# A change to a kernel

A Trainium2 kernel in raw Bass for eight cores. Each change is traced through the code before it is run; then its result is given, and at the end why.

## The inputs

From the reference program:

~~~python
kernel_name = 'mk_seq_preln_d1_jaxref_2048_1e8b78'
def setup_inputs(seed: int = 0):
    np.random.seed(seed)
    _w = jnp.asarray
    def _L0_attn_setup():
        import jax, jax.numpy as jnp
        import numpy as np
        B, S, D, H, DK, DL, DR = (2, 2048, 2048, 16, 128, 512, 64)
        EPS = 1e-06
        def _rmsnorm(x, w):
            return x * jax.lax.rsqrt(jnp.mean(x * x, axis=-1, keepdims=True) + EPS) * w
        def _rope_tables(seq_len, d):
            quarter = d // 4
            freq = (1.0 / 10000.0) ** jnp.linspace(0.0, 1.0, quarter, dtype=jnp.float32)
            freq = jnp.concatenate([freq, jnp.zeros((quarter,), jnp.float32)])
            theta = jnp.arange(seq_len, dtype=jnp.float32)[:, None] * freq[None, :]
            return (jnp.cos(theta), jnp.sin(theta))
        def _apply_rope(x, cos, sin):
            half = x.shape[-1] // 2
            x1, x2 = (x[..., :half], x[..., half:])
            c = cos[None, None, :, :]
            s = sin[None, None, :, :]
            y1 = x1 * c + x2 * s
            y2 = -x1 * s + x2 * c
            return jnp.concatenate([y1, y2], axis=-1)
        key = jax.random.key(seed)
        ks = jax.random.split(key, 9)
        w = lambda k, sh: jax.random.normal(k, sh, jnp.float32) * 0.02
        return {'x': jax.random.normal(ks[0], (B, S, D), jnp.float32), 'wq': w(ks[1], (D, H * DK)), 'w_kv_down': w(ks[2], (D, DL)), 'w_k_rope': w(ks[3], (DL, H * DR)), 'w_k_nope': w(ks[4], (DL, H * (DK - DR))), 'wv': w(ks[5], (DL, H * DK)), 'wo': w(ks[6], (H * DK, D)), 'q_norm_w': jnp.ones((DK,), jnp.float32), 'k_norm_w': jnp.ones((DK,), jnp.float32)}
    _L0_attn_in = _L0_attn_setup()
    def _L0_ffn_setup():
        import jax, jax.numpy as jnp
        import numpy as np
        D_MODEL = 2048
        D_FF = 8192
        BATCH = 4
        SEQ = 2048
        MAX_EXP = 4
        NUM_BITS = 8
        C_CHUNKS = 2
        SCALE = 0.1
        def _pow2_ternary(key, out_dim, in_dim, max_exp):
            k1, k2 = jax.random.split(key)
            t = jax.random.randint(k1, (out_dim, in_dim), -1, 2).astype(jnp.float32)
            e = jax.random.randint(k2, (out_dim, in_dim), 0, max_exp + 1).astype(jnp.float32)
            return t * jnp.exp2(-e)
        def _lookup_act(h):
            total_bits = NUM_BITS * C_CHUNKS
            qmax = 2 ** (total_bits - 1) - 1
            qmin = -2 ** (total_bits - 1)
            q = jnp.clip(jnp.round(h / SCALE), qmin, qmax)
            return jax.nn.gelu(q * SCALE)
        key = jax.random.key(seed)
        kx, k1, k2 = jax.random.split(key, 3)
        x = jax.random.normal(kx, (BATCH, SEQ, D_MODEL), dtype=jnp.float32)
        W1 = _pow2_ternary(k1, D_FF, D_MODEL, MAX_EXP)
        W2 = _pow2_ternary(k2, D_MODEL, D_FF, MAX_EXP)
        return {'x': x, 'W1': W1, 'W2': W2}
    _L0_ffn_in = _L0_ffn_setup()
    _d = {
        "L0_attn_x": _L0_attn_in["x"],
        "L0_attn_wq": _L0_attn_in["wq"],
        "L0_attn_w_kv_down": _L0_attn_in["w_kv_down"],
        "L0_attn_w_k_rope": _L0_attn_in["w_k_rope"],
        "L0_attn_w_k_nope": _L0_attn_in["w_k_nope"],
        "L0_attn_wv": _L0_attn_in["wv"],
        "L0_attn_wo": _L0_attn_in["wo"],
        "L0_attn_q_norm_w": _L0_attn_in["q_norm_w"],
        "L0_attn_k_norm_w": _L0_attn_in["k_norm_w"],
        "L0_ffn_W1": _L0_ffn_in["W1"],
        "L0_ffn_W2": _L0_ffn_in["W2"],
    }
    _x0 = _d["L0_attn_x"]
    _d["L0_attn_x"] = jax.random.normal(jax.random.fold_in(jax.random.key(seed), 1), (8, 2048, 2048), dtype=_x0.dtype)
    del _x0
    return _d
~~~

## The kernel

This version passes the check below. Parts that the changes do not touch are left out, as marked.

~~~python
import contextlib
import numpy as np
import concourse.bass as bass
import concourse.mybir as mybir
from concourse.alu_op_type import AluOpType as OP
from concourse.bass_utils import run_bass_kernel_spmd
F32 = mybir.dt.float32
BF16 = mybir.dt.bfloat16
AF = mybir.ActivationFunctionType
AX = mybir.AxisListType.X
S, D, H, DK, DL, DFF = 2048, 2048, 16, 128, 512, 8192
M32 = float(np.float32(1.5 * 2 ** 23))
M64 = float(1.5 * 2 ** 52)
PI_LO = float(np.nextafter(np.float32(np.pi), np.float32(0.0)))
INV_2PI = float(np.float32(1.0 / (2.0 * np.pi)))
C2PI_HI = 6.28125
C2PI_LO = float(2.0 * np.pi - 6.28125)
EXP_ROOM = 75.0
PERM = list(range(0, 16)) + list(range(32, 48)) + list(range(16, 32)) + list(range(48, 128))
FREQ = [float(f) for f in
        np.float32(1.0 / 10000.0) ** np.linspace(0.0, 1.0, 16, dtype=np.float32)]
BASE = 16512
R2 = BASE
R1 = R2 + 65536
R34 = R1 + 65792
MISC = R34 + 65536
def steps():
    out = []
    for g in range(4):
        for qb in range(4):
            for hh in range(4):
                for kt in range(4 * qb + 4):
                    out.append((g, qb, hh, kt))
    return out
STEPS = steps()
NPAIR = 320
NIT = 646
UNIT_END = [n for n, (g, qb, hh, kt) in enumerate(STEPS) if kt == 4 * qb + 3]
def unit_of(n):
    g, qb, hh, kt = STEPS[n]
    return g * 16 + qb * 4 + hh
def diag_of(n):
    g, qb, hh, kt = STEPS[n]
    return kt - 4 * qb
DIAG_UPTO = [sum(1 for q in range(p + 1) if diag_of(2 * q) >= 0) for p in range(NPAIR)]
COL0 = [256 if diag_of(2 * p) == 2 else 0 for p in range(NPAIR)]
def out_bank(h):
    return 4 + h % 3
def kb_of(i):
    if i < 6:
        return (-26, -22, -18, -14, -6, -2)[i]
    if i < 8:
        return 2 + 6 * (i - 6)
    if i < 16:
        return 16 + 8 * (i - 8)
    return 80 + 9 * (i - 16)
def k_at(i, first, second, third, fourth=None):
    if i < 6:
        return kb_of(i) + first
    if i < 8:
        return kb_of(i) + second
    return kb_of(i) + (third if i < 16 or fourth is None else fourth)
KB = {kb_of(i): i for i in range(64)}
V_AT = {k_at(i, 2, 4, 5): i for i in range(64)}
VE_AT = {k_at(i, 3, 5, 6): i for i in range(64)}
RED_AT = {k_at(i, 3, 6, 7): i for i in range(64)}
NORM_AT = {k_at(i, 6, 9, 11): i for i in range(64)}
def k_tr(i):
    return k_at(i, 8, 12, 15, 16)
IT0 = -28
QKV0 = 57
def its_of(n):
    return range(IT0 + 4 * (n - QKV0), IT0 + 4 * (n - QKV0) + 4)
TSEQ = sorted([(k_tr(i), 0, i) for i in range(64)] +
              [(UNIT_END[u] + 8, 1, u) for u in range(64)])
TIDX = {(kind, i): e for e, (it, kind, i) in enumerate(TSEQ)}
TAT = {}
for _e, (_it, _kind, _i) in enumerate(TSEQ):
    TAT.setdefault(_it, []).append((_kind, _i))
ORDER7 = sorted([(it, 0, "K", i) for it, i in KB.items()] + [(it, 1, "V", i) for it, i in V_AT.items()] +
                [(k_tr(i), 2, "T", i) for i in range(6, 64)])
LAST7 = {ORDER7[e][2:]: ORDER7[e - 1][2:] for e in range(1, len(ORDER7))}
QSEQ = [(r // 8, 8 * hf + r % 8) for hf in range(2) for r in range(16)] + \
       [(g, tc) for g in (2, 3) for tc in range(16)]
QEND = [max(n for n in range(64) if QSEQ[n][0] == g) for g in range(4)]
TILES = []
# ... lines 87 to 90 left out
TPOS = {x: m for m, x in enumerate(TILES)}
QBANK = [TPOS["q", n] % 4 for n in range(64)]
LBANK = [TPOS["l", i] % 4 for i in range(16)]
LN_TR = {m: m + 2 for m in range(6)} | {9 + 2 * k: 8 + k for k in range(8)}
LN_PREP = {m: m + 3 for m in range(5)} | {6 + 2 * k: 8 + k for k in range(8)}
LN_STAT = {m - 1: c for m, c in LN_PREP.items() if m >= 1}
NPRE, NRING = 4, 12
def w_index(tb, part, k):
    return tb * 128 + part * 64 + k
def a_pos(fc):
    if fc < 16:
        return 32 + fc
    if fc < 48:
        return fc - 16
    return fc
def build_nc():
    nc = bass.Bass("TRN2", target_bir_lowering=False)
    def din(name, shape):
        return nc.dram_tensor(name, shape, F32, kind="ExternalInput").ap()
# ... lines 110 to 121 left out
    out_h = nc.dram_tensor("out", [S, D], F32, kind="ExternalOutput").ap()
    w1b_h = nc.dram_tensor("w1b", [64, 128, 2048], BF16, kind="Internal").ap()
    w2b_h = nc.dram_tensor("w2b", [64, 128, 2048], BF16, kind="Internal").ap()
    x2_h = nc.dram_tensor("x2s", [S, D], F32, kind="Internal").ap()
    def sb(name, shape, dt, off):
        return nc.alloc_sbuf_tensor_at(name, [128] + shape, dt, offset=off).ap()
    qT = sb("qT", [16, 2048], BF16, R2)
    xa = [sb(f"xa{i}", [2048], F32, R2 + 32768 + 8192 * i) for i in range(3)]
# ... lines 130 to 140 left out
    tb_one = sb("tb_one", [4], F32, R2 + 9216)
    ln1T = sb("ln1T", [16, 16, 128], BF16, R1)
    kT = [sb("kT0", [4, 2048], BF16, R1), sb("kT1", [4, 2048], BF16, R1 + 32896)]
    vt = [sb("v0", [16, 4, 129], BF16, R1 + 16384), sb("v1", [16, 4, 129], BF16, R1 + 49280)]
    xd = [sb(f"xd{i}", [2048], F32, R1 + 8192 * i) for i in range(3)]
    lnd = [sb(f"lnd{i}", [2048], BF16, R1 + 24576 + 4096 * i) for i in range(2)]
    act = sb("act", [64, 512], BF16, R1)
    wpre = [sb(f"wpre{i}", [2048], BF16, R1 + 49152 + 4096 * i) for i in range(NPRE)]
    latT = sb("latT", [4, 2048], BF16, R34)
    wkv = sb("wkv", [16, 512], BF16, R34 + 16384)
    wk = sb("wk", [4, 2048], BF16, R34 + 16384)
    wq = [sb("wq0", [16, 512], BF16, R34 + 32768), sb("wq1", [16, 512], BF16, R34 + 49152)]
    wv = sb("wv", [4, 2048], BF16, R34 + 32768)
    wo = [sb("wo0", [16, 512], BF16, R34 + 49152)] + \
         [sb(f"wo{i}", [16, 512], BF16, R34 + 16384 * (i - 1)) for i in range(1, 4)]
    wr = [sb(f"wr{i}", [2048], BF16, R34 + 4096 * i) for i in range(NRING)]
    xr = [sb(f"xr{i}", [512], F32, R34 + 49152 + 2048 * i) for i in range(8)]
    ident = sb("ident", [128], BF16, MISC)
    tri = sb("tri", [128], BF16, MISC + 256)
    ck = sb("ck", [16, 16], F32, MISC + 512)
    sk = sb("sk", [16, 16], F32, MISC + 1536)
    Z = MISC + 2560
    cq = sb("cq", [16, 2, 16], F32, Z)
    sq = sb("sq", [16, 2, 16], F32, Z + 2048)
    pt = [sb(f"pt{i}", [1024], BF16, (Z, Z + 2048, Z + 7168)[i]) for i in range(3)]
    qn = [sb(f"qn{i}", [4, 128], BF16, Z + 4096 + 1024 * i) for i in range(2)]
    avt = [sb(f"avt{i}", [4, 128], BF16, Z + 4096 + 1024 * i) for i in range(2)]
    rt1 = sb("rt1", [4, 2, 16], F32, Z + 6144)
    rt2 = sb("rt2", [4, 2, 16], F32, Z + 6656)
    ktoka = [sb(f"ktoka{i}", [4, 128], BF16, R1 + 32896 + 1024 * i) for i in range(2)]
    ktokb = [sb(f"ktokb{i}", [4, 128], BF16, R34 + 49152 + 1024 * i) for i in range(4)]
    ktok = [ktoka[i % 2] if i < 6 else ktokb[i % 4] for i in range(64)]
    KFREE = [None if i < 2 or 6 <= i < 10 else i - 2 if i < 6 else i - 4 for i in range(64)]
    ksq = sb("ksq", [4, 128], F32, Z + 9216)
    t1 = [sb(f"t1{i}", [512], F32, Z + 2048 * i) for i in range(2)]
    t2 = [sb(f"t2{i}", [512], F32, Z + 4096 + 2048 * i) for i in range(2)]
    V0 = Z + 11264
    sqj = sb("sqj", [4, 128], BF16, V0 + 1056)
    bn = [sb(f"bn{i}", [4, 6], F32, V0 + 0 + 96 * i) for i in range(2)]
    mv = [sb(f"mv{i}", [2], F32, V0 + 192 + 32 * i) for i in range(2)]
    sd = [sb(f"sd{i}", [1], F32, V0 + 256 + 32 * i) for i in range(2)]
    rr = [sb(f"rr{i}", [1], F32, V0 + 320 + 32 * i) for i in range(2)]
    nm = [sb(f"nm{i}", [1], F32, V0 + 384 + 32 * i) for i in range(2)]
    qss = [sb(f"qss{i}", [4], F32, V0 + 448 + 32 * i) for i in range(2)]
    qsd = [sb(f"qsd{i}", [4], F32, V0 + 512 + 32 * i) for i in range(2)]
    qr = [sb(f"qr{i}", [4], F32, V0 + 576 + 32 * i) for i in range(2)]
    kss = [sb(f"kss{i}", [4], F32, V0 + 640 + 32 * i) for i in range(2)]
    krs = [sb(f"krs{i}", [4], F32, V0 + 704 + 32 * i) for i in range(2)]
    rl = sb("rl", [4], F32, V0 + 768)
    kwc = sb("kwc", [1], F32, V0 + 800)
    qwc = sb("qwc", [1], F32, V0 + 832)
    nb = sb("nb", [1], F32, V0 + 864)
    eps1 = sb("eps1", [1], F32, V0 + 896)
    eps2 = sb("eps2", [1], F32, V0 + 928)
    epsq = sb("epsq", [1], F32, V0 + 960)
    half = sb("half", [4], F32, V0 + 992)
    kms = sb("kms", [4], F32, V0 + 1024)
    qwb = sb("qwb", [128], F32, Z + 7168)
    kwb = sb("kwb", [128], F32, Z + 7680)
    qkm = sb("qkm", [2], F32, Z + 8192)
    bnd = sb("bnd", [1], F32, Z + 8224)
    def view(ap, off, dims):
        return bass.AP(ap.tensor, ap.offset + off, [[ap.ap[0][0], 128]] + dims)
    with contextlib.ExitStack() as stk:
        spair = [stk.enter_context(nc.psum_tensor(f"s{i}", [128, 1024], F32))[:, :]
                 for i in range(2)]
        bank = [spair[i // 2][:, 512 * (i % 2):512 * (i % 2) + 512] for i in range(4)] + \
               [stk.enter_context(nc.psum_tensor(f"b{i}", [128, 512], F32))[:, :]
                for i in range(4, 8)]
        bankh = [b.bitcast(BF16) for b in bank]
        def sem(name):
            return stk.enter_context(nc.semaphore(name))
        def sems(name, n):
            return [stk.enter_context(nc.semaphore(f"{name}{i}")) for i in range(n)]
# ... lines 215 to 227 left out
        d_o = sems("d_o", 8)
        s_fill = sem("s_fill")
        s_cst = sem("s_cst")
        s_ang = sem("s_ang")
# ... lines 232 to 254 left out
        s_qn = sem("s_qn")
        s_qro = sem("s_qro")
        s_qT = sem("s_qT")
        s_qE = sem("s_qE")
        s_K = sem("s_K")
        s_V = sem("s_V")
        s_kc = sem("s_kc")
        s_ksq = sem("s_ksq")
        s_kred = sem("s_kred")
        s_kms = sem("s_kms")
        s_krs = sem("s_krs")
        s_kro = sem("s_kro")
        s_vE = sem("s_vE")
        s_T = sem("s_T")
        s_TE = sem("s_TE")
        s_S = sem("s_S")
        s_exp = sem("s_exp")
        s_msk = sem("s_msk")
        s_av = sem("s_av")
        s_avE = sem("s_avE")
        s_wo = sem("s_wo")
        s_woE = sem("s_woE")
        s_w = sem("s_w")
        s_f1a = sem("s_f1a")
        s_f1b = sem("s_f1b")
        s_gel = sem("s_gel")
        s_f2 = sem("s_f2")
        s_f2E = sem("s_f2E")
        def sync_prog(sy):
# ... lines 284 to 286 left out
            for c in range(1, 16):
                if c == 1:
                    sy.wait_ge(d_xa[0], 16)
                elif c == 2:
                    sy.wait_ge(d_xa[1], 16)
                else:
                    sy.wait_ge(s_ln, c - 2)
                sy.dma_start(out=xa[c % 3], in_=x_h[c * 128:(c + 1) * 128, :]
                             ).then_inc(d_xa[c % 3], 16)
            sy.wait_ge(s_av, 480)
            for c in range(3):
                sy.dma_start(out=xd[c], in_=x_h[c * 128:(c + 1) * 128, :]).then_inc(d_xd[c], 16)
            sy.wait_ge(d_c[0], 128)
            sy.wait_ge(s_av, 640)
            for w in range(NPRE):
                sy.dma_start(out=wpre[w], in_=w1b_h[w]).then_inc(d_wp[w], 16)
# ... lines 303 to 335 left out
        def gpsimd_prog(g):
            def load_cast(out, in_, sm):
                g.dma_start(out=out, in_=in_, max_dma_last_dim=8192).then_inc(sm, 16)
            def cast_batch(b):
                if b >= 3:
                    g.wait_ge(d_c[b - 3], 128)
                src, dst, k0 = (w1_h, w1b_h, 8 * b) if b < 8 else (w2_h, w2b_h, 8 * (b - 8))
                for k in range(k0, k0 + 8):
                    g.dma_start(out=dst[k], in_=src[k]).then_inc(d_c[b], 16)
            def load_halves(out, in_, sm):
                for p in range(2):
                    load_cast(out[:, 8 * p:8 * p + 8, :], in_[:, 8 * p:8 * p + 8, :], sm)
            load_halves(wq[0], wq_h[0], d_wq[0])
            g.iota(tb_pos, pattern=[[128, 16]], base=0, channel_multiplier=1,
                   allow_small_or_imprecise_dtypes=True)
            for f in range(16):
                g.memset(tb_fr[:, f:f + 1], FREQ[f])
            g.memset(tb_one, 1.0)
            g.memset(eps1, 1e-5)
            g.memset(eps2, 1e-7)
            g.memset(epsq, 1e-6)
            g.memset(half, -0.5)
            g.memset(ident, 1.0)
            g.memset(tri, 1.0).then_inc(s_fill, 1)
            g.wait_ge(s_fill, 1)
            g.affine_select(ident, ident, pattern=[[-1, 128]], compare_op=OP.is_equal, fill=0.0,
                            base=0, channel_multiplier=1)
            g.affine_select(tri, tri, pattern=[[1, 128]], compare_op=OP.is_ge, fill=0.0,
                            base=0, channel_multiplier=-1).then_inc(s_cst, 1)
            g.wait_ge(d_sm, 64)
            g.memset(qwc[0:32, :], 1.0).then_inc(s_cst, 1)
            g.wait_ge(d_wq[0], 32)
            load_halves(wkv, wkv_h, d_kv)
            g.wait_ge(d_kv, 32)
            load_halves(wq[1], wq_h[1], d_wq[1])
            g.wait_ge(s_ln, 14)
            g.wait_ge(d_xa[0], 16 * 6)
# ... lines 373 to 388 left out
            g.wait_ge(s_Q, 57)
            g.memset(vt[0][:, :, :, 128:129], 1.0).then_inc(s_ones, 1)
            def key_part(it):
                if it - 1 in KB:
                    i = KB[it - 1]
                    g.wait_ge(s_kc, i + 1)
                    if i >= 1:
                        g.wait_ge(s_kred, i)
                    g.tensor_tensor(ksq, ktok[i], ktok[i], OP.mult).then_inc(s_ksq, 1)
                if it - 1 in RED_AT:
                    i = RED_AT[it - 1]
                    g.wait_ge(s_kred, i + 1)
                    g.tensor_scalar(kms, kss[i % 2], 128.0 * 1e-6, None, OP.add).then_inc(s_kms, 1)
                    g.wait_ge(s_kms, i + 1)
                    g.tensor_tensor(krs[i % 2], kms, half, OP.pow).then_inc(s_krs, 1)
            for it in range(IT0, 0):
                key_part(it)
            g.wait_ge(s_Q, 64)
            g.memset(vt[1][:, :, :, 128:129], 1.0).then_inc(s_ones, 1)
            for it in range(0, NIT):
                key_part(it)
                if it % 43 == 20 and 5 + it // 43 < 16:
                    cast_batch(5 + it // 43)
                if it == 522:
                    g.wait_ge(s_T, TIDX[0, 63] + 1)
                    g.wait_ge(s_V, 64)
                    for q in range(4):
                        load_cast(wo[q], wo_h[q], d_wo[q])
        def rope(v, buf, ct, st, tc):
            xv = view(buf, 0, [[128, 4], [16, 2], [1, 16]])
            v.tensor_tensor(rt1, xv, ct, OP.mult)
            v.tensor_tensor(rt2, xv, st, OP.mult)
            v.drain()
            v.tensor_tensor(buf[:, :, 0:16], rt1[:, :, 0, :], rt2[:, :, 1, :], OP.add)
            return v.tensor_tensor(buf[:, :, 16:32], rt1[:, :, 1, :], rt2[:, :, 0, :], OP.subtract)
        def vector_prog(v):
            v.wait_ge(s_cst, 1)
            v.tensor_scalar(tb_one[:, 1:2], tb_one[:, 0:1], M64, -M64, OP.add, OP.add)
            v.tensor_tensor(tb_ang, view(tb_pos, 0, [[1, 16], [0, 16]]),
                            view(tb_fr, 0, [[0, 16], [1, 16]]), OP.mult)
            v.drain()
            ang = view(tb_ang, 0, [[1, 256]])
            v.tensor_scalar(tb_one[:, 2:3], tb_one[:, 1:2], -1.0, 1.0, OP.mult, OP.add)
            v.tensor_scalar(tb_u, ang, INV_2PI, None, OP.mult)
            v.drain()
            v.tensor_scalar(tb_a, tb_u, M32, -M32, OP.add, OP.add)
            v.tensor_scalar(tb_b, tb_u, M64, -M64, OP.add, OP.add)
            v.drain()
            v.scalar_tensor_tensor(tb_k, tb_a, tb_one[:, 2:3], tb_b, OP.mult, OP.add)
            v.drain()
            v.scalar_tensor_tensor(tb_a, tb_k, -C2PI_HI, ang, OP.mult, OP.add)
            v.drain()
            v.scalar_tensor_tensor(tb_b, tb_k, -C2PI_LO, tb_a, OP.mult, OP.add)
            v.drain()
            v.tensor_scalar(tb_r, tb_b, PI_LO, -PI_LO, OP.min, OP.max).then_inc(s_ang, 1)
            def stats(c):
                v.wait_ge(d_xa[c % 3], 16 * (c // 3 + 1))
                for j in range(4):
                    v.bn_stats(bn[c % 2][:, j, :], xa[c % 3][:, 512 * j:512 * j + 512])
                v.drain()
                v.bn_aggr(mv[c % 2], bn[c % 2]).then_inc(s_st, 1)
            def factors(c):
                v.wait_ge(s_sd, c + 1)
                v.reciprocal(rr[c % 2], sd[c % 2])
                v.drain()
                v.scalar_tensor_tensor(nm[c % 2], mv[c % 2][:, 0:1], -1.0, rr[c % 2],
                                       OP.mult, OP.mult).then_inc(s_rn, 1)
            def ln_copy(c):
                v.wait_ge(s_lT, 2 * c + 1)
                v.tensor_copy(view(ln1T, c * 2048, [[1, 1024]]), bankh[6]).then_inc(s_lE, 1)
# ... lines 459 to 474 left out
            def bound_squared():
                v.tensor_tensor(qwb, qwb, qwb, OP.mult)
                v.tensor_tensor(kwb, kwb, kwb, OP.mult)
                v.drain()
                v.tensor_reduce(qkm[:, 0:1], qwb, axis=AX, op=OP.max)
                v.tensor_reduce(qkm[:, 1:2], kwb, axis=AX, op=OP.max)
                v.drain()
                v.tensor_tensor(bnd, qkm[:, 0:1], qkm[:, 1:2], OP.mult).then_inc(s_bnd, 1)
            def exp_bias():
                v.wait_ge(s_bsq, 1)
                v.tensor_scalar(nb, nb, -1.0, EXP_ROOM, OP.mult, OP.add)
                v.drain()
                v.tensor_scalar(nb, nb, 0.0, None, OP.min).then_inc(s_nb, 1)
            def q_post(n):
                g, tc = QSEQ[n]
                v.wait_ge(s_qsd, n + 1)
                v.reciprocal(qr[n % 2], qsd[n % 2])
                v.drain()
                if n >= 2:
                    v.wait_ge(s_qT, n - 1)
                v.tensor_tensor(qn[n % 2], view(bank[QBANK[n]], 0, [[128, 4], [1, 128]]),
                                view(qr[n % 2], 0, [[1, 4], [0, 128]]), OP.mult).then_inc(s_qn, 1)
                v.drain()
                rope(v, qn[n % 2], view(cq, tc * 32, [[0, 4], [16, 2], [1, 16]]),
                     view(sq, tc * 32, [[0, 4], [16, 2], [1, 16]]), tc).then_inc(s_qro, 1)
            def q_copy(n):
                g, tc = QSEQ[n]
                v.wait_ge(s_qT, n + 1)
                v.tensor_scalar(qT[:, 4 * g:4 * g + 4, tc * 128:(tc + 1) * 128],
                                view(bankh[4 + n % 2], 0, [[128, 4], [1, 128]]), qwc, None,
                                OP.mult).then_inc(s_qE, 1)
            def key_part(it):
                if it in VE_AT:
                    i = VE_AT[it]
                    g, kt = i // 16, i % 16
                    if g >= 2 and kt == 0:
                        v.wait_ge(s_av, 160 * (g - 1))
                    v.wait_ge(s_V, i + 1)
                    if i == 0:
                        v.wait_ge(s_Q, 57)
                    if i == 16:
                        v.wait_ge(s_Q, 64)
                    v.tensor_copy(vt[g % 2][:, kt, :, 0:128],
                                  view(bank[7], 0, [[128, 4], [1, 128]])).then_inc(s_vE, 1)
                if it in RED_AT:
                    i = RED_AT[it]
                    v.wait_ge(s_ksq, i + 1)
                    v.tensor_reduce(kss[i % 2], ksq, axis=AX, op=OP.add).then_inc(s_kred, 1)
                if it in NORM_AT:
                    i = NORM_AT[it]
                    v.wait_ge(s_krs, i + 1)
                    v.tensor_tensor(ktok[i], ktok[i],
                                    view(krs[i % 2], 0, [[1, 4], [0, 128]]), OP.mult)
                    v.drain()
                    tc = i % 16
                    rope(v, ktok[i], view(ck, tc * 16, [[0, 4], [0, 2], [1, 16]]),
                         view(sk, tc * 16, [[0, 4], [0, 2], [1, 16]]), tc).then_inc(s_kro, 1)
            def key_copy(i):
                g, kt = i // 16, i % 16
                v.wait_ge(s_T, TIDX[0, i] + 1)
                v.tensor_scalar(kT[g % 2][:, :, kt * 128:(kt + 1) * 128],
                                view(bankh[6 if i < 6 else 7], 0, [[128, 4], [1, 128]]), kwc, None,
                                OP.mult).then_inc(s_TE, 1)
            def out_copy(u):
                g, qb, hh = u // 16, u // 4 % 4, u % 4
                v.wait_ge(s_T, TIDX[1, u] + 1)
                v.tensor_copy(qT[:, 4 * g + hh, qb * 512:(qb + 1) * 512],
                              bankh[out_bank(2 * u + 1)][:, 0:512]).then_inc(s_TE, 1)
            def key_steps(its):
                for it in its:
                    key_part(it)
                    for kind, i in TAT.get(it, []):
                        key_copy(i)
# ... lines 548 to 551 left out
            v.wait_ge(s_cst, 2)
            for m, (kind, n) in enumerate(TILES):
                if m in LN_PREP:
                    factors(LN_PREP[m])
# ... lines 556 to 563 left out
                if m in LN_TR:
                    ln_copy(LN_TR[m])
                if kind == "q":
                    if n == 32:
                        bound_squared()
                    if n == 34:
                        exp_bias()
                    if n >= QKV0:
                        key_steps(its_of(n)[2:4])
            def av_out(u):
                b = [bank[out_bank(2 * u)], bank[out_bank(2 * u + 1)]]
                if u >= 2:
                    v.wait_ge(s_T, TIDX[1, u - 2] + 1)
                else:
                    v.wait_ge(s_qT, 64)
                v.wait_ge(s_av, UNIT_END[u] + 1)
                for p in range(2):
                    v.reciprocal(rl[:, 2 * p:2 * p + 2], view(b[p], 128, [[129, 2]]))
                v.drain()
                for p in range(2):
                    v.tensor_tensor(avt[u % 2][:, 2 * p:2 * p + 2, :],
                                    view(b[p], 0, [[129, 2], [1, 128]]),
                                    view(rl, 2 * p, [[1, 2], [0, 128]]), OP.mult
                                    ).then_inc(s_avE, 1)
            def mask(p):
                c0 = COL0[p]
                tiles = view(pt[p % 3], c0, [[640, 2], [1, 128]])
                v.wait_ge(s_exp, p + 1)
                v.tensor_tensor(tiles, tiles, view(tri, 0, [[0, 2], [1, 128]]), OP.mult
                                ).then_inc(s_msk, 1)
            for it in range(0, NIT):
                if it < 2:
                    q_copy(62 + it)
                p = (it - 3) // 2
                if it % 2 == 1 and 0 <= p < NPAIR and diag_of(2 * p) >= 0:
                    mask(p)
                if it - 5 in UNIT_END:
                    av_out(unit_of(it - 5))
                key_part(it)
                for kind, i in TAT.get(it, []):
                    if kind == 0:
                        key_copy(i)
                    else:
                        out_copy(i)
            def factors2(c):
                v.wait_ge(s_r2, c + 1)
                v.reciprocal(rr[c % 2], sd[c % 2])
                v.drain()
                v.scalar_tensor_tensor(nm[c % 2], mv[c % 2][:, 0:1], -1.0, rr[c % 2],
                                       OP.mult, OP.mult).then_inc(s_n2, 1)
            def ln_copy2(c):
                for p in range(2):
                    v.wait_ge(s_T2, 2 * c + p + 1)
                    v.tensor_copy(qT[:, 8 * p:8 * p + 8, c * 128:(c + 1) * 128],
                                  view(bankh[6 + p], 0, [[128, 8], [1, 128]])).then_inc(s_E2, 1)
            for c in range(16):
                v.wait_ge(d_xd[c % 3], 16 * (c // 3 + 1))
                for dq in range(4):
                    wi = 4 * c + dq
                    v.wait_ge(s_wo, wi + 1)
                    xs = xd[c % 3][:, 512 * dq:512 * dq + 512]
                    v.tensor_tensor(xs, bank[wi % 4], xs, OP.add).then_inc(s_woE, 1)
                    v.drain()
                    v.bn_stats(bn[c % 2][:, dq, :], xs)
# ... lines 628 to 634 left out
            def f1_out(tb, fc):
                k = tb * 64 + fc
                v.wait_ge(s_w, w_index(tb, 0, fc) + 1)
                v.tensor_scalar(t1[k % 2], bank[4 * (tb % 2) + fc % 4], M32, -M32, OP.add, OP.add
                                ).then_inc(s_f1a, 1)
                v.drain()
                if k >= 2:
                    v.wait_ge(s_gel, k - 1)
                v.tensor_scalar(t2[k % 2], t1[k % 2], 32767.0, -32768.0, OP.min, OP.max
                                ).then_inc(s_f1b, 1)
# ... lines 645 to 660 left out
        def scalar_prog(s):
# ... lines 662 to 668 left out
            def root(c):
                s.wait_ge(s_st, c + 1)
                s.activation(sd[c % 2], mv[c % 2][:, 1:2], AF.Sqrt, bias=eps1).then_inc(s_sd, 1)
            def apply(c):
                s.wait_ge(s_rn, c + 1)
                if c >= 2:
                    s.wait_ge(s_lT, 2 * (c - 2) + 2)
                s.activation(lna[c % 2], xa[c % 3], AF.Identity, scale=rr[c % 2], bias=nm[c % 2]
                             ).then_inc(s_ln, 1)
            def ln_copy(c):
                s.wait_ge(s_lT, 2 * c + 2)
                s.activation(view(ln1T, c * 2048 + 1024, [[1, 1024]]), bankh[7], AF.Copy
                             ).then_inc(s_lF, 1)
# ... lines 682 to 690 left out
            def key_part(it):
                if it in KB:
                    i = KB[it]
                    s.wait_ge(s_K, i + 1)
                    if i == 0:
                        s.wait_ge(s_Q, 57)
                    if KFREE[i] is not None:
                        s.wait_ge(s_T, TIDX[0, KFREE[i]] + 1)
                    s.activation(view(ktok[i], 0, [[1, 512]]), bank[7], AF.Copy
                                 ).then_inc(s_kc, 1)
            def latent_copy(i):
                tb, dl = i // 4, i % 4
                s.wait_ge(s_lat, i + 1)
                s.activation(latT[:, dl, tb * 512:tb * 512 + 512], bank[LBANK[i]], AF.Copy
                             ).then_inc(s_latE, 1)
            def q_root(n):
                s.wait_ge(s_Q, n + 1)
                if n >= 2:
                    s.wait_ge(s_qn, n - 1)
                for hh in range(4):
                    a = s.activation(sqj[:, hh, :], bank[QBANK[n]][:, hh * 128:(hh + 1) * 128],
                                     AF.Square, accum_out=qss[n % 2][:, hh:hh + 1])
                a.then_inc(s_qss, 1)
                s.wait_ge(s_qss, n + 1)
                s.activation(qsd[n % 2], qss[n % 2], AF.Sqrt, scale=1.0 / 128.0, bias=epsq
                             ).then_inc(s_qsd, 1)
# ... lines 717 to 736 left out
            s.wait_ge(s_nb, 1)
            s.wait_ge(s_qro, 64)
            for it in range(0, NIT):
                if it % 2 == 0 and it // 2 < NPAIR:
# ... lines 741 to 743 left out
                    s.activation(view(pt[p % 3], COL0[p], cols), view(spair[p % 2], COL0[p], cols),
                                 AF.Exp, bias=nb).then_inc(s_exp, 1)
                key_part(it)
            for c in range(16):
# ... lines 748 to 767 left out
        def tensor_prog(t):
            def ln_t(c):
                t.wait_ge(s_ln, c + 1)
                for p in range(2):
                    if c >= 1:
                        t.wait_ge(s_lE if p == 0 else s_lF, c)
                    for i in range(8):
                        dc = 8 * p + i
                        tr = t.transpose(bankh[6 + p][:, i * 128:(i + 1) * 128],
                                         lna[c % 2][:, dc * 128:(dc + 1) * 128], ident)
                    tr.then_inc(s_lT, 1)
            def bank_free(m):
                if m >= 4:
                    kind, k = TILES[m - 4]
                    if kind == "q":
                        t.wait_ge(s_qn, k + 1)
                    else:
                        t.wait_ge(s_latE, k + 1)
            def latent(tb, dl):
                i = tb * 4 + dl
                bank_free(TPOS["l", i])
                for dc in range(16):
                    mm = t.matmul(bank[LBANK[i]], wkv[:, dc, dl * 128:(dl + 1) * 128],
                                  ln1T[:, 4 * tb:4 * tb + 4, dc, :],
                                  start=(dc == 0), stop=(dc == 15))
                mm.then_inc(s_lat, 1)
            def q_mm(n, part=range(16)):
                g, tc = QSEQ[n]
# ... lines 796 to 804 left out
                if part[-1] == 15:
                    mm.then_inc(s_Q, 1)
            def q_t(n):
                t.wait_ge(s_qro, n + 1)
                if n >= 2:
                    t.wait_ge(s_qE, n - 1)
                for hh in range(4):
                    tr = t.transpose(bankh[4 + n % 2][:, hh * 128:(hh + 1) * 128],
                                     qn[n % 2][:, hh, :], ident)
                tr.then_inc(s_qT, 1)
            def bank7_free(kind, i):
                was, j = LAST7[kind, i]
                if was == "K":
                    t.wait_ge(s_kc, j + 1)
                elif was == "V":
                    t.wait_ge(s_vE, j + 1)
                else:
                    t.wait_ge(s_TE, TIDX[0, j] + 1)
            def key_part(it):
                if it in KB:
                    i = KB[it]
                    if i == 0:
                        t.wait_ge(d_wk, 16)
                        t.wait_ge(s_latE, 16)
                        t.wait_ge(s_lE, 16)
                        t.wait_ge(s_lF, 16)
                    else:
                        bank7_free("K", i)
                    g, kt = i // 16, i % 16
                    for dl in range(4):
                        mm = t.matmul(bank[7], latT[:, dl, kt * 128:(kt + 1) * 128],
                                      wk[:, dl, g * 512:(g + 1) * 512],
                                      start=(dl == 0), stop=(dl == 3))
                    mm.then_inc(s_K, 1)
                if it in V_AT:
                    i = V_AT[it]
                    if i == 0:
                        t.wait_ge(d_wv, 16)
                    bank7_free("V", i)
                    g, kt = i // 16, i % 16
                    for dl in range(4):
                        mm = t.matmul(bank[7], latT[:, dl, kt * 128:(kt + 1) * 128],
                                      wv[:, dl, g * 512:(g + 1) * 512],
                                      start=(dl == 0), stop=(dl == 3))
                    mm.then_inc(s_V, 1)
            def key_t(i):
                if i >= 6:
                    bank7_free("T", i)
                elif i >= 1:
                    t.wait_ge(s_TE, TIDX[0, i - 1] + 1)
                t.wait_ge(s_kro, i + 1)
                for hh in range(4):
                    tr = t.transpose(bankh[6 if i < 6 else 7][:, hh * 128:(hh + 1) * 128],
                                     ktok[i][:, hh, :], ident)
                tr.then_inc(s_T, 1)
            def out_t(u):
                t.wait_ge(s_avE, 2 * u + 2)
                for qc in range(4):
                    tr = t.transpose(bankh[out_bank(2 * u + 1)][:, qc * 128:(qc + 1) * 128],
                                     avt[u % 2][:, qc, :], ident)
                tr.then_inc(s_T, 1)
            def key_steps(its):
                for it in its:
                    key_part(it)
                    for kind, i in TAT.get(it, []):
                        key_t(i)
            t.wait_ge(s_cst, 1)
            for c in range(2):
                ln_t(c)
            for m, (kind, n) in enumerate(TILES):
                if kind == "l":
                    if n == 0:
                        t.wait_ge(d_kv, 32)
                    latent(n // 4, n % 4)
                elif n < QKV0:
                    q_mm(n)
                else:
# ... lines 882 to 884 left out
                if m in LN_TR:
                    ln_t(LN_TR[m])
                if kind == "q" and n >= 2:
                    q_t(n - 2)
                if kind == "q" and n >= QKV0:
                    key_steps(its_of(n)[2:4])
            t.wait_ge(s_ones, 2)
            def score(p):
                c0 = COL0[p]
                for n in (2 * p, 2 * p + 1):
                    g, qb, hh, kt = STEPS[n]
                    if hh == 0 and kt >= 4 * qb:
                        t.wait_ge(s_TE, TIDX[0, 16 * g + kt] + 1)
                    if n == 480:
                        t.wait_ge(s_qE, 64)
                    if n % 2 == 0:
                        if p >= 2:
                            t.wait_ge(s_exp, p - 1)
                        else:
                            t.wait_ge(s_qn, 62 + 2 * p)
                    mm = t.matmul(bank[n % 4][:, c0:512], kT[g % 2][:, hh, kt * 128:(kt + 1) * 128],
                                  qT[:, 4 * g + hh, qb * 512 + c0:(qb + 1) * 512],
                                  start=True, stop=True)
                mm.then_inc(s_S, 1)
            def out_bank_free(h):
                if h < 2:
                    t.wait_ge(s_qE, 64)
                elif h == 2:
                    t.wait_ge(s_TE, TIDX[0, 5] + 1)
                elif h % 2 == 0:
                    t.wait_ge(s_TE, TIDX[1, (h - 4) // 2] + 1)
                else:
                    t.wait_ge(s_avE, h - 2)
            def weigh(n):
                g, qb, hh, kt = STEPS[n]
                u, j, p = unit_of(n), diag_of(n), n // 2
                if hh == 0 and kt >= 4 * qb:
                    t.wait_ge(s_vE, 16 * g + kt + 1)
                if j >= 0:
                    t.wait_ge(s_msk, DIAG_UPTO[p])
                else:
                    t.wait_ge(s_exp, p + 1)
                for qc in range(max(j, 0), 4):
                    h = 2 * u + qc // 2
                    if kt == 0 and qc % 2 == 0:
                        out_bank_free(h)
                    c = 512 * (n % 2) + qc * 128
                    mm = t.matmul(bank[out_bank(h)][:, (qc % 2) * 129:(qc % 2) * 129 + 129],
                                  pt[p % 3][:, c:c + 128], vt[g % 2][:, kt, hh, :],
                                  start=(kt == 0 and qc % 2 == 0), stop=(j == qc and qc % 2 == 1))
                mm.then_inc(s_av, 1)
            for it in range(0, NIT):
                if it % 2 == 0 and it // 2 < NPAIR:
                    score(it // 2)
                if it < 2:
                    q_t(62 + it)
                if it % 2 == 1 and 0 <= (it - 5) // 2 < NPAIR:
                    weigh(it - 5)
                    weigh(it - 4)
# ... lines 944 to 949 left out
            def wo_mm(c, dq):
                wi = 4 * c + dq
                if c == 0:
                    t.wait_ge(d_wo[dq], 16)
                if wi == 0:
                    t.wait_ge(s_exp, NPAIR)
                if wi >= 4:
                    t.wait_ge(s_woE, wi - 3)
                for h in range(16):
                    mm = t.matmul(bank[wi % 4], qT[:, h, c * 128:(c + 1) * 128], wo[dq][:, h, :],
                                  start=(h == 0), stop=(h == 15))
                mm.then_inc(s_wo, 1)
            def ln_t2(c):
                t.wait_ge(s_a2, c + 1)
                if c == 0:
                    t.wait_ge(s_avE, 128)
                for p in range(2):
                    if c >= 1:
                        t.wait_ge(s_E2, 2 * (c - 1) + p + 1)
                    for i in range(8):
                        dc = 8 * p + i
                        tr = t.transpose(bankh[6 + p][:, i * 128:(i + 1) * 128],
                                         lnd[c % 2][:, dc * 128:(dc + 1) * 128], ident)
                    tr.then_inc(s_T2, 1)
# ... lines 974 to 982 left out
            def wait_weight(w):
                if w < NPRE:
                    t.wait_ge(d_wp[w], 16)
                    return wpre[w]
                r = w - NPRE
                t.wait_ge(d_w[r % NRING], 16 * (r // NRING + 1))
                return wr[r % NRING]
            def f1_mm(tb, fc):
# ... lines 991 to 1000 left out
                for dc in range(16):
                    mm = t.matmul(bank[4 * (tb % 2) + fc % 4], wt[:, dc * 128:(dc + 1) * 128],
                                  qT[:, dc, tb * 512:(tb + 1) * 512],
                                  start=(dc == 0), stop=(dc == 15))
                mm.then_inc(s_w, 1)
            def f2_bank_free(tb, dq, tcl):
                if dq == 0:
                    if tb == 0:
                        t.wait_ge(s_E2, 32)
                    else:
                        t.wait_ge(s_f2E, ((tb - 1) * 4 + 3) * 4 + tcl + 1)
                elif dq == 1:
                    t.wait_ge(s_f1a, tb * 64 + 61 + tcl)
                else:
                    t.wait_ge(s_f2E, (tb * 4 + dq - 2) * 4 + tcl + 1)
            def f2_mm(tb, dq, fq):
# ... lines 1017 to 1019 left out
                def one(fs, tcl):
                    fc = fq * 4 + fs
                    if fc == 0:
                        f2_bank_free(tb, dq, tcl)
                    if dq == 0 and tcl == 0:
                        t.wait_ge(s_gel, tb * 64 + fc + 1)
                    col = a_pos(fc)
                    return t.matmul(bank[b0 + tcl], act[:, col, tcl * 128:(tcl + 1) * 128],
                                    wt[:, fs * 512:(fs + 1) * 512],
                                    start=(fc == 0), stop=(fc == 63))
# ... lines 1030 to 1033 left out
                else:
                    for tcl in range(4):
                        for fs in range(4):
                            mm = one(fs, tcl)
                        if tcl < 3:
                            mm.then_inc(s_f2, 1)
                mm.then_inc(s_w, 1)
            for tb in range(4):
                for fc in range(64):
# ... lines 1043 to 1055 left out
_NC_CACHE = None
def kernel(L0_attn_x, L0_attn_wq, L0_attn_w_kv_down, L0_attn_w_k_rope,
# ... lines 1058 to 1084 left out
    if _NC_CACHE is None:
        _NC_CACHE = build_nc()
# ... lines 1087 to 1091 left out
~~~

## The check

Each version is built for the chip and then run in the instruction-level simulator with its race detector on. The run must end, and the outputs must be finite and agree with the reference within bounds. A version can fail by a data race, a semaphore race, a deadlock, NaN or inf, wrong values, a read of memory that it has not written, or a refusal by the build. The simulator fills memory that was never written with NaN and refuses most reads of bytes that still belong to an earlier tile.

## Change 1, to the kernel above

~~~diff
--- before.py
+++ after.py
@@ -42,8 +42,8 @@
 def diag_of(n):
     g, qb, hh, kt = STEPS[n]
     return kt - 4 * qb
-DIAG_UPTO = [sum(1 for q in range(p + 1) if diag_of(2 * q) >= 0) for p in range(NPAIR)]
 COL0 = [256 if diag_of(2 * p) == 2 else 0 for p in range(NPAIR)]
+MASKED = -30000.0
 def out_bank(h):
     return 4 + h % 3
 def kb_of(i):
@@ -51,22 +51,20 @@
         return (-26, -22, -18, -14, -6, -2)[i]
     if i < 8:
         return 2 + 6 * (i - 6)
+    if i < 12:
+        return 16 + 8 * (i - 8)
     if i < 16:
-        return 16 + 8 * (i - 8)
-    return 80 + 9 * (i - 16)
-def k_at(i, first, second, third, fourth=None):
-    if i < 6:
-        return kb_of(i) + first
-    if i < 8:
-        return kb_of(i) + second
-    return kb_of(i) + (third if i < 16 or fourth is None else fourth)
+        return 50 + 10 * (i - 12)
+    return 90 + 19 * (i - 16) // 2
+def k_at(i, first, second, third):
+    return kb_of(i) + (first if i < 6 else second if i < 8 else third)
 KB = {kb_of(i): i for i in range(64)}
 V_AT = {k_at(i, 2, 4, 5): i for i in range(64)}
 VE_AT = {k_at(i, 3, 5, 6): i for i in range(64)}
-RED_AT = {k_at(i, 3, 6, 7): i for i in range(64)}
-NORM_AT = {k_at(i, 6, 9, 11): i for i in range(64)}
+RED_AT = {k_at(i, 3, 6, 8): i for i in range(64)}
+NORM_AT = {k_at(i, 4, 7, 9): i for i in range(64)}
 def k_tr(i):
-    return k_at(i, 8, 12, 15, 16)
+    return k_at(i, 8, 13, 15 if i < 12 else 18)
 IT0 = -28
 QKV0 = 57
 def its_of(n):
@@ -156,7 +154,7 @@
     wr = [sb(f"wr{i}", [2048], BF16, R34 + 4096 * i) for i in range(NRING)]
     xr = [sb(f"xr{i}", [512], F32, R34 + 49152 + 2048 * i) for i in range(8)]
     ident = sb("ident", [128], BF16, MISC)
-    tri = sb("tri", [128], BF16, MISC + 256)
+    negm = sb("negm", [128], BF16, MISC + 256)
     ck = sb("ck", [16, 16], F32, MISC + 512)
     sk = sb("sk", [16, 16], F32, MISC + 1536)
     Z = MISC + 2560
@@ -168,6 +166,8 @@
     rt1 = sb("rt1", [4, 2, 16], F32, Z + 6144)
     rt2 = sb("rt2", [4, 2, 16], F32, Z + 6656)
     ktoka = [sb(f"ktoka{i}", [4, 128], BF16, R1 + 32896 + 1024 * i) for i in range(2)]
+    krt = [[sb(f"krt{j}{i}", [4, 2, 16], F32, at + 512 * j) for j in range(2)]
+           for i, at in enumerate((R1 + 34944, Z + 6144))]
     ktokb = [sb(f"ktokb{i}", [4, 128], BF16, R34 + 49152 + 1024 * i) for i in range(4)]
     ktok = [ktoka[i % 2] if i < 6 else ktokb[i % 4] for i in range(64)]
     KFREE = [None if i < 2 or 6 <= i < 10 else i - 2 if i < 6 else i - 4 for i in range(64)]
@@ -194,7 +194,7 @@
     eps2 = sb("eps2", [1], F32, V0 + 928)
     epsq = sb("epsq", [1], F32, V0 + 960)
     half = sb("half", [4], F32, V0 + 992)
-    kms = sb("kms", [4], F32, V0 + 1024)
+    kms = [sb(f"kms{i}", [4], F32, V0 + 1024 + 1056 * i) for i in range(2)]
     qwb = sb("qwb", [128], F32, Z + 7168)
     kwb = sb("kwb", [128], F32, Z + 7680)
     qkm = sb("qkm", [2], F32, Z + 8192)
@@ -263,13 +263,14 @@
         s_kred = sem("s_kred")
         s_kms = sem("s_kms")
         s_krs = sem("s_krs")
+        s_kno = sem("s_kno")
+        s_krp = sem("s_krp")
         s_kro = sem("s_kro")
         s_vE = sem("s_vE")
         s_T = sem("s_T")
         s_TE = sem("s_TE")
         s_S = sem("s_S")
         s_exp = sem("s_exp")
-        s_msk = sem("s_msk")
         s_av = sem("s_av")
         s_avE = sem("s_avE")
         s_wo = sem("s_wo")
@@ -356,11 +357,11 @@
             g.memset(epsq, 1e-6)
             g.memset(half, -0.5)
             g.memset(ident, 1.0)
-            g.memset(tri, 1.0).then_inc(s_fill, 1)
+            g.memset(negm, 0.0).then_inc(s_fill, 1)
             g.wait_ge(s_fill, 1)
             g.affine_select(ident, ident, pattern=[[-1, 128]], compare_op=OP.is_equal, fill=0.0,
                             base=0, channel_multiplier=1)
-            g.affine_select(tri, tri, pattern=[[1, 128]], compare_op=OP.is_ge, fill=0.0,
+            g.affine_select(negm, negm, pattern=[[1, 128]], compare_op=OP.is_ge, fill=MASKED,
                             base=0, channel_multiplier=-1).then_inc(s_cst, 1)
             g.wait_ge(d_sm, 64)
             g.memset(qwc[0:32, :], 1.0).then_inc(s_cst, 1)
@@ -395,12 +396,26 @@
                     if i >= 1:
                         g.wait_ge(s_kred, i)
                     g.tensor_tensor(ksq, ktok[i], ktok[i], OP.mult).then_inc(s_ksq, 1)
-                if it - 1 in RED_AT:
-                    i = RED_AT[it - 1]
-                    g.wait_ge(s_kred, i + 1)
-                    g.tensor_scalar(kms, kss[i % 2], 128.0 * 1e-6, None, OP.add).then_inc(s_kms, 1)
+                if it in NORM_AT:
+                    i = NORM_AT[it]
+                    tc = i % 16
+                    r1, r2 = krt[0 if i < 6 else 1]
+                    kv = view(ktok[i], 0, [[128, 4], [16, 2], [1, 16]])
                     g.wait_ge(s_kms, i + 1)
-                    g.tensor_tensor(krs[i % 2], kms, half, OP.pow).then_inc(s_krs, 1)
+                    g.tensor_tensor(krs[i % 2], kms[i % 2], half, OP.pow).then_inc(s_krs, 1)
+                    g.wait_ge(s_krs, i + 1)
+                    g.tensor_tensor(ktok[i], ktok[i], view(krs[i % 2], 0, [[1, 4], [0, 128]]),
+                                    OP.mult).then_inc(s_kno, 1)
+                    g.wait_ge(s_kno, i + 1)
+                    if i == 6:
+                        g.wait_ge(s_qro, 64)
+                    g.tensor_tensor(r1, kv, view(ck, tc * 16, [[0, 4], [0, 2], [1, 16]]), OP.mult)
+                    g.tensor_tensor(r2, kv, view(sk, tc * 16, [[0, 4], [0, 2], [1, 16]]), OP.mult
+                                    ).then_inc(s_krp, 1)
+                    g.wait_ge(s_krp, i + 1)
+                    g.tensor_tensor(ktok[i][:, :, 0:16], r1[:, :, 0, :], r2[:, :, 1, :], OP.add)
+                    g.tensor_tensor(ktok[i][:, :, 16:32], r1[:, :, 1, :], r2[:, :, 0, :],
+                                    OP.subtract).then_inc(s_kro, 1)
             for it in range(IT0, 0):
                 key_part(it)
             g.wait_ge(s_Q, 64)
@@ -409,7 +424,7 @@
                 key_part(it)
                 if it % 43 == 20 and 5 + it // 43 < 16:
                     cast_batch(5 + it // 43)
-                if it == 522:
+                if it == 557:
                     g.wait_ge(s_T, TIDX[0, 63] + 1)
                     g.wait_ge(s_V, 64)
                     for q in range(4):
@@ -520,15 +535,11 @@
                     i = RED_AT[it]
                     v.wait_ge(s_ksq, i + 1)
                     v.tensor_reduce(kss[i % 2], ksq, axis=AX, op=OP.add).then_inc(s_kred, 1)
-                if it in NORM_AT:
-                    i = NORM_AT[it]
-                    v.wait_ge(s_krs, i + 1)
-                    v.tensor_tensor(ktok[i], ktok[i],
-                                    view(krs[i % 2], 0, [[1, 4], [0, 128]]), OP.mult)
                     v.drain()
-                    tc = i % 16
-                    rope(v, ktok[i], view(ck, tc * 16, [[0, 4], [0, 2], [1, 16]]),
-                         view(sk, tc * 16, [[0, 4], [0, 2], [1, 16]]), tc).then_inc(s_kro, 1)
+                    if i >= 2:
+                        v.wait_ge(s_krs, i - 1)
+                    v.tensor_scalar(kms[i % 2], kss[i % 2], 128.0 * 1e-6, None, OP.add
+                                    ).then_inc(s_kms, 1)
             def key_copy(i):
                 g, kt = i // 16, i % 16
                 v.wait_ge(s_T, TIDX[0, i] + 1)
@@ -570,35 +581,26 @@
                         exp_bias()
                     if n >= QKV0:
                         key_steps(its_of(n)[2:4])
-            def av_out(u):
-                b = [bank[out_bank(2 * u)], bank[out_bank(2 * u + 1)]]
-                if u >= 2:
+            def av_out(u, p):
+                b = bank[out_bank(2 * u + p)]
+                if p == 0 and u >= 2:
                     v.wait_ge(s_T, TIDX[1, u - 2] + 1)
-                else:
+                elif p == 0:
                     v.wait_ge(s_qT, 64)
-                v.wait_ge(s_av, UNIT_END[u] + 1)
-                for p in range(2):
-                    v.reciprocal(rl[:, 2 * p:2 * p + 2], view(b[p], 128, [[129, 2]]))
+                v.wait_ge(s_av, UNIT_END[u] + (1 if p == 1 else -1))
+                v.reciprocal(rl[:, 2 * p:2 * p + 2], view(b, 128, [[129, 2]]))
                 v.drain()
-                for p in range(2):
-                    v.tensor_tensor(avt[u % 2][:, 2 * p:2 * p + 2, :],
-                                    view(b[p], 0, [[129, 2], [1, 128]]),
-                                    view(rl, 2 * p, [[1, 2], [0, 128]]), OP.mult
-                                    ).then_inc(s_avE, 1)
-            def mask(p):
-                c0 = COL0[p]
-                tiles = view(pt[p % 3], c0, [[640, 2], [1, 128]])
-                v.wait_ge(s_exp, p + 1)
-                v.tensor_tensor(tiles, tiles, view(tri, 0, [[0, 2], [1, 128]]), OP.mult
-                                ).then_inc(s_msk, 1)
+                v.tensor_tensor(avt[u % 2][:, 2 * p:2 * p + 2, :],
+                                view(b, 0, [[129, 2], [1, 128]]),
+                                view(rl, 2 * p, [[1, 2], [0, 128]]), OP.mult
+                                ).then_inc(s_avE, 1)
             for it in range(0, NIT):
                 if it < 2:
                     q_copy(62 + it)
-                p = (it - 3) // 2
-                if it % 2 == 1 and 0 <= p < NPAIR and diag_of(2 * p) >= 0:
-                    mask(p)
+                if it - 3 in UNIT_END:
+                    av_out(unit_of(it - 3), 0)
                 if it - 5 in UNIT_END:
-                    av_out(unit_of(it - 5))
+                    av_out(unit_of(it - 5), 1)
                 key_part(it)
                 for kind, i in TAT.get(it, []):
                     if kind == 0:
@@ -902,9 +904,13 @@
                             t.wait_ge(s_exp, p - 1)
                         else:
                             t.wait_ge(s_qn, 62 + 2 * p)
+                    j = diag_of(n)
                     mm = t.matmul(bank[n % 4][:, c0:512], kT[g % 2][:, hh, kt * 128:(kt + 1) * 128],
                                   qT[:, 4 * g + hh, qb * 512 + c0:(qb + 1) * 512],
-                                  start=True, stop=True)
+                                  start=True, stop=(j < 0))
+                    if j >= 0:
+                        mm = t.matmul(bank[n % 4][:, 128 * j:128 * j + 128], ident, negm,
+                                      start=False, stop=True)
                 mm.then_inc(s_S, 1)
             def out_bank_free(h):
                 if h < 2:
@@ -920,10 +926,7 @@
                 u, j, p = unit_of(n), diag_of(n), n // 2
                 if hh == 0 and kt >= 4 * qb:
                     t.wait_ge(s_vE, 16 * g + kt + 1)
-                if j >= 0:
-                    t.wait_ge(s_msk, DIAG_UPTO[p])
-                else:
-                    t.wait_ge(s_exp, p + 1)
+                t.wait_ge(s_exp, p + 1)
                 for qc in range(max(j, 0), 4):
                     h = 2 * u + qc // 2
                     if kt == 0 and qc % 2 == 0:
~~~

### Trace

1. The diff, in order.
 - Constants: `DIAG_UPTO` goes and `MASKED` comes.
 - `kb_of`, `k_at`, `RED_AT`, `NORM_AT`, `k_tr`: new schedule for the 64 key blocks, which also feeds `TSEQ`, `TAT`, `ORDER7` and `LAST7`.
 - `tri` becomes `negm`, at the same bytes.
 - `krt` is new at R1+34944 and Z+6144; `kms` becomes two buffers; `s_kno` and `s_krp` are added and `s_msk` removed.
 - GpSimd: takes over the key normalisation and rope, and the `wo` load moves from it 522 to it 557.
 - Vector: computes `kms`, loses norm, rope and `mask`, and `av_out` is split per bank.
 - Tensor: `score` gains a mask matmul, and `weigh` waits on `s_exp` alone.

2. Space. R2=16512, R1=82048, R34=147840, MISC=213376, Z=215936, V0=227200. `sqj` covers V0+1056 to V0+2080, and `kms[1]` starts at V0+2080=229280 and ends at 229296. A partition has 229376 active bytes, so it fits. `kms[0]` ends at V0+1040, below `sqj`.

3. Mask matmul. Does the add land on the score? `affine_select(negm, ...)` keeps 0 where column - partition >= 0 and puts -30000 elsewhere. The score has keys on partitions and queries in columns, so key > query is masked. The first matmul has `start=True` over `[:, c0:512]`; the second has `start=False` over columns 128j to 128j+128. For j=2 and 3, c0=256, so those columns are inside what the first wrote. The Trainium skill's PSUM page says that a matmul without the first flag accumulates where the bit is set, which the first matmul has just done. `mm.then_inc(s_S, 1)` sits on the pair's last matmul. `ident` and `negm` are covered by `t.wait_ge(s_cst, 1)`. Closed.

4. Removed `mask`. Its `s_exp` wait goes. `weigh` reads `pt` after `t.wait_ge(s_exp, p + 1)`, and no printed line uses `s_msk` any more. The guard on the exp's own overwrite of `pt` lies in lines left out, 741 to 743.

5. `av_out` split. For half 0 the wait is `UNIT_END[u] - 1`, that is, steps up to UNIT_END-2 complete. The last write to the first bank (qc 0 and 1) is at j=1, which is step UNIT_END-2. The count fits. The two halves give `s_avE` 2u+1 and 2u+2, as `out_t` and `out_bank_free` expect.

6. GpSimd rope buffers. Does `krt[0]`, R1+34944 to 35968, hit live `ln1T`? It is chunk 8, bytes 32768 to 36864. The K chain for i=0 starts behind scalar's `s.wait_ge(s_Q, 57)`, after which only tc 9 to 15 remain. `krt[1]` shares bytes with `rt1` and `rt2`; `if i == 6: g.wait_ge(s_qro, 64)` orders it after the last query rope. The reads of r1 and r2 follow `g.wait_ge(s_krp, i + 1)`. Closed.

7. `kms`: vector writes buffer i%2 after `v.wait_ge(s_krs, i - 1)`, so the pow of i-2 has read it. The reduce for i waits on `s_ksq`, which GpSimd issues at it = kb+1, before its `NORM_AT` wait on `s_kms`. No cycle here.

8. Bank 7 with the new schedule, by numbers.
 - i=6: K 2, V 6, VE 7, T 15.
 - i=7: K 8, V 12, VE 13, T 8+13=21.
 - i=8: K 16, V 16+5=21, VE 16+6=22, T 31.
 - i=9: K 24, V 29, T 39.
 Two entries fall on it 21: V of 8 and T of 7. `ORDER7` sorts V (1) before T (2), so the list runs (16,K,8), (21,V,8), (21,T,7), (24,K,9). Hence `LAST7["T", 7]` is ("V", 8).

9. What does that ask of tensor? `key_t(7)` calls `bank7_free("T", 7)`, which takes the branch `t.wait_ge(s_vE, j + 1)` with j=8, so `s_vE >= 9`. The ninth increment comes only from vector's `key_part` at `VE_AT`, it 22.

10. What does vector do first? Its main loop runs, at each it, `key_part(it)` and then `for kind, i in TAT.get(it, [])`. At it 21, `VE_AT` has no entry (13 is i=7, 22 is i=8). `TAT[21]` holds (0, 7), so `key_copy(7)` runs and waits `v.wait_ge(s_T, TIDX[0, 7] + 1)`. That count needs the increment of `key_t(7)` itself, since tensor issues its transposes in `TSEQ` order.

11. The question is whether anything breaks the loop. Tensor cannot pass `key_t(7)` until `s_vE` reaches 9; vector cannot reach it 22 until `s_T` counts T of 7. `s_vE` has no other producer in the printed code. Tensor's iteration lines 944 to 949 are left out, but either order of V and T there leaves the wait on `s_vE >= 9`: with T first, V of 8 would not even be issued. The cycle is certain on every schedule.

12. Does the earlier version avoid it? There T of 7 was at 8+12=20, before V of 8 at 21, and its predecessor in bank 7 was K of 8 at 16, whose evacuation is on scalar. So the tie is new.

13. Other ties: i=11 has K 40 and T 55, and i=12 has K 50, V 55, VE 56. This is the same shape at it 55, a second cycle. Later blocks are clear: i=16 has T 108 against V of 17 at 104 and K of 18 at 109; i=17 has T 117 against V of 18 at 114 and K of 19 at 118. The last, i=63, has K 536, V 541 and T 554, before the `wo` load at 557.

14. Weighing. The mask, the softmax split and the buffers close on their lines. The schedule does not: at it 21 tensor waits for vector's copy of V 8 while vector waits for tensor's transpose of K 7. The expected first failure is a deadlock.

Verdict before the run: it deadlocks (chance of passing: 4 in 100).

### Result

The version deadlocked.

~~~text
DeadlockException: Deadlock detected!
simulate(): machine quiescent with 5 timeline(s) still parked — deadlock:
  Core 0: PE waits for DVE, DVE waits for PE.
  Core 0: PE is stuck at I-11322 (EventSemaphore, just before kernel.py:859): s_vE (Sem209) is 8 and must be >= 9. DVE I-3668 (TensorCopy, kernel.py:532) would add 1, but comes 3 instructions after I-3665, where DVE is stuck; 55 more instructions would add to it.
  Core 0: DVE is stuck at I-3665 (EventSemaphore, just before kernel.py:546): s_T (Sem210) is 10 and must be >= 11. PE I-11327 (Matmult, kernel.py:859) would add 1, but comes 5 instructions after I-11322, where PE is stuck; 117 more instructions would add to it.
  Core 0: SP is stuck at I-205 (EventSemaphore, just before kernel.py:299): s_av (Sem214) is 18 and must be >= 480. PE I-11339 (Matmult, kernel.py:935) would add 1, but comes 17 instructions after I-11322, where PE is stuck; 621 more instructions would add to it.
  Core 0: ACT is stuck at I-7447 (EventSemaphore, just before kernel.py:746): s_S (Sem212) is 11 and must be >= 12. PE I-11334 (Matmult, kernel.py:912) would add 1, but comes 12 instructions after I-11322, where PE is stuck; 308 more instructions would add to it.
  Core 0: PL is stuck at I-1655 (EventSemaphore, just before kernel.py:398): s_kc (Sem201) is 9 and must be >= 10. ACT I-7452 (Activation, kernel.py:701) would add 1, but comes 5 instructions after I-7447, where ACT is stuck; 54 more instructions would add to it.
~~~

## Trying a fix

Step 9 of the trace, with steps 10 and 11, found this cycle: PE's `s_vE` is 8 of 9 at `key_t(7)`, and DVE's `s_T` is 10 of 11 at `key_copy(7)`. Step 13 found the same shape at it 55. Both K transposes must precede the following V.

~~~diff
--- before.py
+++ after.py
@@ -65,5 +65,5 @@
 NORM_AT = {k_at(i, 4, 7, 9): i for i in range(64)}
 def k_tr(i):
-    return k_at(i, 8, 13, 15 if i < 12 else 18)
+    return k_at(i, 8, 12, 14 if i < 12 else 18)
 IT0 = -28
 QKV0 = 57
~~~

T of 7 moves to 20, before V of 8 at 21, and T of 11 to 54, before V of 12 at 55. Their predecessors become K of 8 and K of 12, freed by scalar. T of 8, 9 and 10 now share an it with the preceding VE, which vector runs first in `key_part`. NORM and the score deadlines still fit. The remaining risk is a hidden race in the Pool rope, the mask matmul or the left-out lines. Chance of passing: 82 in 100.

The patched version passed the check.

The pass confirms that the cycle is gone and that nothing it hid fails the check; the patched version was not run on a chip. It cures the fault and keeps the whole change. It gives up one slot of schedule slack between the Pool rope and the transpose for blocks 6 to 11. "Both K transposes must precede the following V" is too strong: where the score deadlines allow it, a transpose in the same slot as that V's `VE_AT` also works, since vector runs `key_part` before `key_copy`; blocks 8 to 10 have this shape. Shifting the V through `kb_of` could separate the ties too.

## Why change 1 failed

The rule comes from the code: a transpose into bank 7 waits until the bank's previous user in `LAST7` has been evacuated, so that evacuation has to come, on its own engine, before that engine waits on the transpose. Before the change, T of 7 at it 20 had K of 8 before it, evacuated by scalar, and T of 11 at it 55 had V of 12 at 53 before it, which vector evacuated at it 54, before its own wait on T of 11. The cycle lies in semaphore waits in the programs themselves, so a chip would likely hang too (not run).

The trace in hindsight. The deciding steps, 8 to 11, hold, and the message bears them out. Step 13 named the second tie; the recount agrees, and the patched version has T of 11 at 54, before V of 12. Step 4 left the guard on `pt` to left-out lines, and step 11 argued for either order of the left-out tensor lines. The patched version passing, with the mask matmul and the split `av_out` unchanged, supports the closings of steps 3 and 5 in the simulator, and those of steps 6 and 7 on the Pool rope and `kms`.

To carry over. When a hand-made schedule is shifted, recompute the order of users of each shared PSUM bank, ties included. Then check that the evacuation each user waits for comes, on the evacuating engine, before that engine waits on the user itself.
